# Vision transformer block: sigmoid attention, slot-routed experts, and final normalisation

A Trainium2 kernel in raw Bass, and a series of changes to it. Each change is traced through the code, then its result is given.

The first phase runs over 64 images of 196 tokens as a pipeline: in each step the tensor engine computes the scores of image b, finishes attention and the output projection of image b - 1, and projects images b + 1 and b + 2. It writes `ps_av`, `ps_x`, `ps_y` and `ps_z` in PSUM banks 4 to 7, and `ps_y` serves both `qk01` and `o_proj`. The scalar engine applies the sigmoid and evacuates projections, the vector engine splits queries and keys into parts and makes residual rows and statistics, and the sync engine moves data through DRAM. Later phases form slot logits, two softmaxes, expert layers, the combination and a last normalisation. Engines are ordered by semaphores, most of which count images or stages, and many buffers are doubled by the image's parity.

## The inputs

The reference program's inputs, by name, type and shape:

~~~text
x: float32 [64, 3, 224, 224]
L0_tok_Wp: float32 [192, 768]
L0_tok_bp: float32 [192]
L0_attn_bias: float32 []
L0_attn_Wq: float32 [192, 192]
L0_attn_bq: float32 [192]
L0_attn_Wk: float32 [192, 192]
L0_attn_bk: float32 [192]
L0_attn_Wv: float32 [192, 192]
L0_attn_bv: float32 [192]
L0_attn_Wo: float32 [192, 192]
L0_attn_bo: float32 [192]
L0_ffn_slots: float32 [64, 192]
L0_ffn_scale: float32 [64]
L0_ffn_fc1_weight: float32 [64, 192, 768]
L0_ffn_fc1_bias: float32 [64, 768]
L0_ffn_fc2_weight: float32 [64, 768, 192]
L0_ffn_fc2_bias: float32 [64, 192]
L0_ffn_norm_weight: float32 [192]
~~~

## The kernel

This version passes the check below. Parts that the changes do not touch are left out, as marked.

~~~python
from contextlib import ExitStack
from collections import namedtuple
import concourse.bass as bass
from concourse import mybir
F32 = mybir.dt.float32
BF16 = mybir.dt.bfloat16
ALU = mybir.AluOpType
ACT = mybir.ActivationFunctionType
AX_X = mybir.AxisListType.X
NB, NTOK, D = 64, 196, 192
PATCH = 768
HEADS, HD = 12, 16
NS, F = 64, 768
TT = 2
TP = NTOK // TT
KT = 2
KP = D // KT
PK = PATCH // 128
FK = F // 128
PAIRS = HEADS // 2
STRIPS = 4
MT = 3
HPT = HEADS // MT
PARTS = 3
Q_STACK, K_STACK = (0, 0, 0, 1, 1, 2), (0, 1, 2, 0, 1, 0)
STACK = len(Q_STACK) * HD
EPS = 1e-5
BANK = 512
SBUF_WORDS = 53200
NPAIR = NS // 2
At = namedtuple("At", "n half par")
def nxt(b):
    return At(b.n + 1, b.half + b.par % 2, (b.par + 1) % 2)
def prv(b):
    return At(b.n - 1, b.half - 1 + b.par % 2, (b.par + 1) % 2)
def at(n):
    return At(n, n // 2, n % 2)
def later(b, n):
    return not isinstance(b.n, int) or b.n >= n
def apart(engine, done, value):
    engine.wait_ge(done, value)
SLOTS_AT = 16
LCOEF_AT = 13
RING = 4
LOWEST = -3.4028234e38
Ringed = namedtuple("Ringed", "n half par turn ring")
def ringed(i, u):
    return Ringed(RING * i + u, 2 * i + u // 2, u % 2, i + u // RING, u % RING)
class Step:
    def __init__(self, i, u):
        self.i, self.u = i, u
    def has(self, lag):
        return not isinstance(self.i, int) or 0 <= RING * self.i + self.u - lag < NPAIR
    def back(self, lag):
        return ringed(self.i, self.u - lag)
def route(engine, step):
    for n in range(-1, 2 * RING):
        step(Step(n // RING, n % RING))
    with engine.Fori(2, NPAIR // RING - 1) as i:
        for u in range(RING):
            step(Step(i, u))
    for u in range(RING + 4):
        step(Step(NPAIR // RING - 1, u))
class Layout:
    def __init__(self, arena, start):
        self.arena, self.at = arena, start
    def take(self, parts, *dims):
        size = 1
        for d in dims:
# ... lines 70 to 77 left out
        return ap
    def take_bf16(self, parts, *dims):
        size = 1
        for d in dims:
            size *= d
        names = "abcde"[:len(dims)]
        kw = {n: d for n, d in zip(names, dims)}
        return self.take(parts, size // 2).bitcast(BF16).rearrange(
            f"p ({' '.join(names)}) -> p {' '.join(names)}", **kw)
def vit_tower(nc, x, wp, bp, attn_bias, wqk, bqk, wv, bv, wo, bo, slots, scale, w1, w2, b2,
              norm_w, norm_c, ident_d, out):
    qk_dram = nc.dram_tensor("qk_parts", (2, MT, PARTS, 128, NTOK), BF16, kind="Internal").ap()
    lc_dram = nc.dram_tensor("logit_coefficients", (NB, NTOK), F32, kind="Internal").ap()
    y2_dram = nc.dram_tensor("slot_outputs", (NPAIR, 2, NB, D), F32, kind="Internal").ap()
    with ExitStack() as ctx:
        def sem(name):
            return ctx.enter_context(nc.semaphore(name))
        arena = ctx.enter_context(nc.sbuf_tensor("arena", [128, SBUF_WORDS], F32))
        psum = ctx.enter_context(nc.psum_tensor("psum", [128, 8 * BANK], F32))
        def bank(i, n=1):
            return psum[:, i * BANK:(i + n) * BANK]
# ... lines 99 to 176 left out
        ps_av, ps_x, ps_y, ps_z = bank(4), bank(5), bank(6), bank(7)
        def tiles(b, p, n):
            return b[0:p, 0:2 * n].rearrange("p (t n) -> p t n", t=2)
        const_in = sem("const_in")
# ... lines 181 to 226 left out
        CONSTS = 16 * len(consts)
# ... lines 228 to 230 left out
        def _(sp):
            def load_x(b):
                sp.wait_ge(tok_done, b.n - 1)
                sp.dma_start(xs[b.par], x[bass.ds(b.n, 1)].rearrange("a p k n -> (a p) k n")
                             ).then_inc(x_in[b.par], 16)
            def restack(b, fresh=False):
                for w, made in ((0, qk01_parts), (1, qk2_parts)):
                    if w == 0 and not fresh:
                        sp.wait_ge(stack_in[b.par], 16 * 2 * len(Q_STACK) * b.half)
                    sp.wait_ge(made, b.n + 1)
                    sp.dma_start(qk_dram[b.par, (0, 2)[w]:(2, MT)[w]].rearrange("m c p n -> p (m c) n"),
                                 parts[w].rearrange("p m c n -> p (m c) n")).then_inc(parts_out[w], 16)
                if not fresh:
                    sp.wait_ge(sc_done, PAIRS * (b.n - 1))
# ... lines 245 to 251 left out
            for n in range(2):
                sp.dma_start(xs[n], x[n]).then_inc(x_in[n], 16)
                for tile, src in (consts[0:4] if n == 0 else consts[4:]):
                    sp.dma_start(tile, src).then_inc(const_in, 16)
            def step(b, more=True, fresh=False):
                if more:
                    load_x(nxt(nxt(b)))
                restack(b, fresh)
# ... lines 260 to 266 left out
            def load_w1(j):
                for half, used in enumerate((fc1_half, fc1_done)):
                    if later(j, 2):
                        sp.wait_ge(used, j.n - 1)
                    sp.dma_start(w1_s[j.par][:, half].rearrange("p s k f -> p s (k f)"),
                                 w1[bass.ds(2 * j.n, 2), half].rearrange("s p k f -> p s (k f)")
                                 ).then_inc(w1_in[j.par][half], 16)
            def load_w2(j):
                for half, used in enumerate((fc2_half, fc2_done)):
                    if later(j, 2):
                        sp.wait_ge(used, j.n - 1)
                    ks = slice(half * (FK // 2), (half + 1) * (FK // 2))
                    sp.dma_start(w2_s[j.par][:, :, ks, :].rearrange("p s k d -> p s (k d)"),
                                 w2[bass.ds(2 * j.n, 2), :, ks, :].rearrange("s p k d -> p s (k d)")
                                 ).then_inc(w2_in[j.par][half], 16)
            def store_y2(j):
                sp.wait_ge(y2_ready, j.n + 1)
                sp.dma_start(y2_dram[bass.ds(j.n, 1)].rearrange("a s b d -> (a s b) d"), y2o[j.par]
                             ).then_inc(y2_out[j.par], 16)
            def load_lc(p):
                if later(p, 2):
                    sp.wait_ge(zs_ready, p.n - 1)
                for u in range(2):
                    sp.dma_start(lcb[p.par][NS * u:NS * u + NS, :],
                                 lc_dram[bass.ds(2 * p.n + u, 1), :].to_broadcast([NS, NTOK])
                                 ).then_inc(lc_in[p.par], 16)
# ... lines 293 to 298 left out
            load_lc(at(1))
            with sp.Fori(1, NPAIR // 2) as i:
                load_lc(At(2 * i, i, 0))
                load_lc(At(2 * i + 1, i, 1))
# ... lines 303 to 308 left out
            load_w1(at(2))
            def step(j, w1_too=True):
                ahead = nxt(nxt(j))
                if w1_too:
                    load_w1(nxt(ahead))
                load_w2(ahead)
                store_y2(j)
            with sp.Fori(0, NPAIR // 2 - 2) as i:
                step(At(2 * i, i, 0))
                step(At(2 * i + 1, i, 1))
            step(at(NPAIR - 4))
            step(at(NPAIR - 3), w1_too=False)
            for n in (NPAIR - 2, NPAIR - 1):
                store_y2(at(n))
# ... lines 323 to 326 left out
            def load_y2(i):
                if later(i, RING):
                    sp.wait_ge(cm_done, i.n - RING + 1)
                for e in range(2):
                    sp.dma_start(y2s[i.ring][NS * e:NS * e + NS, :],
                                 y2_dram[:, :, bass.ds(2 * i.n + e, 1), :].rearrange("j s a d -> (j s a) d")
                                 ).then_inc(y2_in[i.ring], 16)
            for u in range(RING):
                load_y2(ringed(0, u))
            with sp.Fori(1, NPAIR // RING) as i:
                for u in range(RING):
                    load_y2(ringed(i, u))
            for s in out_done:
                sp.wait_ge(s, 16 * (NPAIR // RING))
        @block.tensor
        def _(pe):
            mm, tr = nc.tensor.matmul, nc.tensor.transpose
            def tok(b, part):
                if part == 0:
                    if b.par == 0:
                        for landed in x_in:
                            pe.wait_ge(landed, 16 * (b.half + 1))
                    if later(b, 2):
                        pe.wait_ge(v_ready, b.n)
                    elif b.n == 1:
                        pe.wait_ge(hT_ready, 1)
                        pe.wait_ge(next_ready, 1)
                if b.par == 0 and part == 0:
                    for k in range(PK):
                        for u in range(2):
                            mm(ps_x[64 * u:64 * u + 64, NTOK:2 * NTOK], wp_s[:, k, 128:D], xs[u][:, k, :],
                               start=k == 0, stop=k == PK - 1)
                ks = range(PK) if b.par == 0 else range(part * (PK // 2), (part + 1) * (PK // 2))
                if b.par == 1 or part == 1:
                    for k in ks:
                        last = mm(ps_x[:, 0:NTOK], wp_s[:, k, 0:128], xs[b.par][:, k, :],
                                  start=k == 0, stop=k == PK - 1)
                if part == 1:
                    last.then_inc(tok_done, 1)
            def qk_tiles(b, tiles_in, bankap, done):
                for i, m in enumerate(tiles_in):
                    for k in range(KT):
                        last = mm(bankap[:, i * NTOK:(i + 1) * NTOK], wqk_s[:, k, m * 128:(m + 1) * 128],
                                  hT[b.par][:, k, :], start=k == 0, stop=k == KT - 1)
                last.then_inc(done, 1)
            def qk01(b):
                pe.wait_ge(hT_ready, b.n + 1)
                if later(b, 3):
                    pe.wait_ge(r_ready, b.n - 2)
                elif b.n == 1:
                    pe.wait_ge(qk01_rest, 1)
                qk_tiles(b, (0, 1), ps_y, qk01_done)
            def qk2(b):
                if later(b, 2):
                    pe.wait_ge(hb_ready, b.n)
                elif b.n == 1:
                    pe.wait_ge(qk2_rest, 1)
                qk_tiles(b, (2,), ps_z, qk2_done)
            def by_token(lhs, w, bankap, done):
                o = tiles(bankap, TP, D)
                for t in range(TT):
                    for k in range(KT):
                        last = mm(o[:, t, :], lhs[:, k, t * TP:(t + 1) * TP], w[:, k, :],
                                  start=k == 0, stop=k == KT - 1)
                last.then_inc(done, 1)
            def values(b):
                pe.wait_ge(hT_ready, max(b.n + 1, 2) if isinstance(b.n, int) else b.n + 1)
                if b.par == 0:
                    pe.wait_ge(next_ready, b.half + 1)
                if not later(b, 2) and b.n == 1:
                    pe.wait_ge(v_ready, 1)
                by_token(hT[b.par], wv_s, ps_x, v_done)
            def h_transposed1(b):
                pe.wait_ge(qk2_rest, max(b.n + 1, 2) if isinstance(b.n, int) else b.n + 1)
                if not later(b, 2) and b.n == 1:
                    pe.wait_ge(hb_ready, 1)
                o = tiles(ps_z, TP, D)
                for t in range(TT):
                    for k in range(KT):
                        last = tr(o[:, t, k * KP:(k + 1) * KP], hT[b.par][:, k, t * TP:(t + 1) * TP],
                                  ident[0:KP, 0:KP])
                last.then_inc(tr_done, 1)
            def scores(b, g, first=False):
                if g == 0:
                    pe.wait_ge(stack_in[b.par], 16 * 2 * len(Q_STACK) * (b.half + 1))
                if not (first and g < 2):
                    pe.wait_ge(sig_done, 6 * b.n + g - 1)
                q_st, k_st = stacks[0][b.par], stacks[1][b.par]
                for a in range(2):
                    h = 2 * g + a
                    for t in range(TT):
                        last = mm(ps_sc[g % 2][0:TP, a, t * NTOK:(t + 1) * NTOK],
                                  k_st[:, h, t * TP:(t + 1) * TP], q_st[:, h, :],
                                  start=True, stop=True)
                last.then_inc(sc_done, 1)
            def attend(b, half, first=False):
                pe.wait_ge(sig_done, 6 * b.n + (4, 6)[half])
                if half == 0:
                    pe.wait_ge(v_ready, b.n + 1)
                    if not first:
                        pe.wait_ge(aT_ready, b.n)
                def strip(c, g, a, t, start, stop):
                    vt = vz[b.par][:, t, 4 * g + 2 * a:4 * g + 2 * a + 2, :]
                    return mm(ps_av[32 * c:32 * c + 32, half * NTOK:(half + 1) * NTOK],
                              vt.rearrange("p a f -> p (a f)"), sig[:, g, a, t, :], start=start, stop=stop)
                if half == 0:
                    for a in range(2):
                        for t in range(TT):
                            for c in range(STRIPS):
                                last = strip(c, c, a, t, a == 0 and t == 0, a == 1 and t == TT - 1)
                else:
                    for t in range(TT):
                        for c in range(STRIPS):
                            last = strip(c, STRIPS + c // 2, c % 2, t, t == 0, t == TT - 1)
                last.then_inc(av_done, 1)
            def o_proj(b):
                pe.wait_ge(aT_ready, b.n + 1)
                pe.wait_ge(qk01_rest, min(b.n + 3, NB) if isinstance(b.n, int) else b.n + 3)
                if isinstance(b.n, int) and b.n >= NB - 2:
                    pe.wait_ge(r_ready, b.n)
                by_token(aT, wo_s, ps_y, o_done)
            def step(b, first=False, project_next=True, value_next=True):
                ahead = nxt(nxt(b))
                scores(b, 0, first)
                if not first:
                    attend(prv(b), 1)
                if value_next:
                    values(nxt(b))
                scores(b, 1, first)
                if value_next:
                    h_transposed1(nxt(b))
                if project_next:
                    tok(ahead, 0)
                scores(b, 2)
                if project_next:
                    tok(ahead, 1)
                scores(b, 3)
                if not first:
                    o_proj(prv(b))
                scores(b, 4)
                attend(b, 0, first)
                scores(b, 5)
                if project_next:
                    qk01(ahead)
                    qk2(ahead)
            pe.wait_ge(const_in, CONSTS)
            for n in range(2):
                for part in range(2):
                    tok(at(n), part)
                qk01(at(n))
                qk2(at(n))
            values(at(0))
            h_transposed1(at(0))
            step(at(0), first=True)
            with pe.Fori(0, NB // 2 - 2) as i:
                step(At(2 * i + 1, i, 1))
                step(At(2 * i + 2, i + 1, 0))
            step(at(NB - 3))
            step(at(NB - 2), project_next=False)
            step(at(NB - 1), project_next=False, value_next=False)
            attend(at(NB - 1), 1)
            o_proj(at(NB - 1))
            pe.wait_ge(r_ready, NB)
            pe.wait_ge(hb_ready, NB)
            pe.wait_ge(tables_dve, LCOEF_AT)
# ... lines 492 to 497 left out
            def h_transposed(p):
# ... lines 499 to 502 left out
                for u in range(2):
                    o = tiles(bank(u), KP, NTOK)
                    for k in range(KT):
                        for t in range(TT):
# ... lines 507 to 509 left out
            def logits(p):
                pe.wait_ge(hT2_ready, p.n + 1)
                if later(p, 1):
                    pe.wait_ge(zs_ready, p.n)
                for k in range(KT):
                    for u in range(2):
                        last = mm(bank(2)[NS * u:NS * u + NS, 0:NTOK], slwT[:, k, :], hT2[p.par][:, u, k, :],
                                  start=k == 0, stop=k == KT - 1)
                last.then_inc(lg_done, 1)
            def logit_rows(p):
                pe.wait_ge(zs_ready, p.n + 1)
                if later(p, 1):
                    pe.wait_ge(zm_ready, p.n)
                for t in range(TT):
                    last = tr(bank(3)[0:TP, 2 * NS * t:2 * NS * (t + 1)], zs[p.par][:, t * TP:(t + 1) * TP], ident)
                last.then_inc(zr_done, 1)
# ... lines 526 to 547 left out
            def y_transposed(p):
                pe.wait_ge(ys_ready, p.n + 1)
                if later(p, 1):
                    pe.wait_ge(yT_ready, p.n)
                for k in range(KT):
                    last = tr(bank(7)[0:KP, 2 * NS * k:2 * NS * (k + 1)], ys[p.par][:, k * KP:(k + 1) * KP], ident)
                last.then_inc(yT_done, 1)
            def pe_step(s):
                for lag, stage in ((3, weights_transposed), (1, logits), (4, y_transposed), (3, slot_inputs),
                                   (0, h_transposed), (1, logit_rows)):
                    if s.has(lag):
                        stage(s.back(lag))
# ... lines 560 to 563 left out
            def fc1(j, fresh=False):
# ... lines 565 to 567 left out
                for half in range(2):
                    pe.wait_ge(w1_in[j.par][half], 16 * (j.half + 1))
                    for k in range(KT):
                        K = KP + 1 if k == KT - 1 else KP
# ... lines 572 to 577 left out
            def hidden_transposed(j):
                pe.wait_ge(hid_ready, j.n + 1)
                if later(j, 1):
                    pe.wait_ge(hidT_ready, j.n)
                for k in range(FK):
                    last = tr(bank(4, 2)[:, k * 128:(k + 1) * 128], hid[:, k * 128:(k + 1) * 128], ident)
                last.then_inc(hidT_done, 1)
            def fc2(j):
# ... lines 586 to 588 left out
                for half in range(2):
# ... lines 590 to 594 left out
                    last.then_inc((fc2_half, fc2_done)[half], 1)
            def expert(j, last=False, fresh=False):
                hidden_transposed(j)
                if not last:
                    fc1(nxt(j), fresh)
                fc2(j)
            fc1(at(0), fresh=True)
            expert(at(0), fresh=True)
            with pe.Fori(0, NPAIR // 2 - 1) as i:
                expert(At(2 * i + 1, i, 1))
                expert(At(2 * i + 2, i + 1, 0))
            expert(at(NPAIR - 1), last=True)
            def combine(i):
                pe.wait_ge(y2_biased, i.n + 1)
# ... lines 609 to 611 left out
                for t in range(TT):
                    for e in range(2):
                        last = mm(bank(2 * i.ring + e)[0:TP, t * D:(t + 1) * D],
                                  cst[i.ring][64 * e:64 * e + 64, t * TP:(t + 1) * TP],
                                  y2s[i.ring][64 * e:64 * e + 64, :], start=True, stop=True)
                last.then_inc(cm_done, 1)
            pe.wait_ge(hid_ready, NPAIR)
            pe.wait_ge(y2_ready, NPAIR)
            for u in range(RING):
                combine(ringed(0, u))
            with pe.Fori(1, NPAIR // RING) as i:
                for u in range(RING):
                    combine(ringed(i, u))
        @block.scalar
        def _(act):
            fn = nc.scalar.activation
            def sigmoid(b, g, first=False):
                act.wait_ge(sc_done, 6 * b.n + g + 1)
                if not first:
                    act.wait_ge(av_done, 2 * b.n + g // STRIPS - 1)
                fn(sig[:, g].rearrange("p a t n -> p a (t n)"), ps_sc[g % 2][0:TP, :, 0:TT * NTOK],
                   ACT.Sigmoid, bias=abias, scale=float(D) ** -0.5).then_inc(sig_done, 1)
            def h_out(b):
                act.wait_ge(tok_done, b.n + 1)
                if later(b, 2):
                    act.wait_ge(tr_done, b.n)
                moves = [(slice(0, KP), 0, slice(0, KP), 0), (slice(64, KP), 1, slice(KP, 128), 0)]
                if b.par == 0:
                    moves.append((slice(0, 64), 1, slice(0, 64), 1))
                for dst, tile, src, part in moves:
                    last = fn(hT[b.par][dst, tile, :], ps_x[src, part * NTOK:(part + 1) * NTOK], ACT.Identity,
                              bias=bp_c[src, part:part + 1])
                last.then_inc(hT_ready, 1)
            def attention_out(b, fresh=False):
                act.wait_ge(av_done, 2 * b.n + 2)
                if not fresh:
                    act.wait_ge(o_done, b.n)
                fn(aT, tiles(ps_av, 128, NTOK), ACT.Copy).then_inc(aT_ready, 1)
            def next_h_out(b):
                fn(hT[1][0:64, 1, :], ps_x[64:128, NTOK:2 * NTOK], ACT.Identity,
                   bias=bp_c[64:128, 1:2]).then_inc(next_ready, 1)
            def high_part(b, w):
                act.wait_ge((qk01_done, qk2_done)[w], b.n + 1)
                if later(b, 1):
                    act.wait_ge(parts_out[w], 16 * b.n)
                for i in range((2, 1)[w]):
                    m = 2 * w + i
                    last = fn(parts[w][:, i, 0, :], (ps_y, ps_z)[w][:, i * NTOK:(i + 1) * NTOK],
                              ACT.Identity, bias=bqk_c[:, m:m + 1])
                last.then_inc((qk01_high, qk2_high)[w], 1)
            def step(b, first=False, early=False, project_next=True):
                ahead = nxt(nxt(b))
                sigmoid(b, 0, first)
                if not first:
                    attention_out(prv(b), fresh=early)
                sigmoid(b, 1, first)
                sigmoid(b, 2, first)
                if project_next:
                    h_out(ahead)
                sigmoid(b, 3, first)
                if project_next and ahead.par == 0:
                    next_h_out(ahead)
                sigmoid(b, 4, first)
                sigmoid(b, 5, first)
                if project_next:
                    high_part(ahead, 0)
                    high_part(ahead, 1)
            act.wait_ge(const_in, CONSTS)
            for n in range(2):
                h_out(at(n))
                if n == 0:
                    next_h_out(at(n))
                high_part(at(n), 0)
                high_part(at(n), 1)
            step(at(0), first=True)
            step(at(1), early=True)
            step(at(2))
            with act.Fori(1, NB // 2 - 2) as i:
                step(At(2 * i + 1, i, 1))
                step(At(2 * i + 2, i + 1, 0))
            step(at(NB - 3))
            step(at(NB - 2), project_next=False)
            step(at(NB - 1), project_next=False)
            attention_out(at(NB - 1))
            act.wait_ge(tables_dve, 1)
            fn(lcoef, tmp, ACT.Sqrt).then_inc(tables_act, 1)
            act.wait_ge(tables_dve, 2)
            fn(slot_s[:, 1:2], slot_s[:, 0:1], ACT.Sqrt).then_inc(tables_act, 1)
            act.wait_ge(tables_dve, 7)
            fn(lcoef, tmp, ACT.Sqrt).then_inc(tables_act, 1)
            fn(ssu, ssu, ACT.Sqrt).then_inc(tables_act, 1)
            def normalise(p):
                if later(p, 4):
                    act.wait_ge(y_done, p.n - 3)
                    act.wait_ge(h1_kept, p.n - 3)
                for t in range(TT):
                    row = bass.ds(4 * p.n + t, 1)
                    last = fn(h1s[p.ring][:, 0, t, :], res[:, row, :].rearrange("p a d -> p (a d)"),
                              ACT.Identity, bias=nmr[:, row], scale=rstd[:, row])
                last.then_inc(h1_ready[0], 1)
            def hT2_out(p):
                act.wait_ge(hT2_done, p.n + 1)
                if later(p, 2):
                    act.wait_ge(lg_done, p.n - 1)
                fn(hT2[p.par].rearrange("p u k n -> p u (k n)"),
                   bank(0, 2).rearrange("p (u n) -> p u n", u=2)[0:KP, :, 0:KT * NTOK],
                   ACT.Identity).then_inc(hT2_ready, 1)
            def exp_slots(p):
                act.wait_ge(zm_ready, p.n + 1)
                fn(ez[p.par], ez[p.par], ACT.Exp).then_inc(ez_ready, 1)
            def exp_tokens(p):
                act.wait_ge(nmt_ready, p.n + 1)
                if later(p, 2):
                    act.wait_ge(d_done, p.n - 1)
                fn(pt[p.par], zs[p.par], ACT.Exp, bias=nmt[p.par], accum_out=zt[p.par]).then_inc(pt_ready, 1)
            def comb_out(p):
                act.wait_ge(e_done, p.n + 1)
                fn(comb[:, bass.ds(p.n, 1), :].rearrange("p a n -> p (a n)"),
                   bank(5)[:, 0:NTOK], ACT.Copy).then_inc(comb_ready, 1)
            def y_out(p):
                act.wait_ge(y_done, p.n + 1)
                if later(p, 2):
                    act.wait_ge(yT_done, p.n - 1)
                fn(ys[p.par], bank(6)[:, 0:D], ACT.Copy).then_inc(ys_ready, 1)
            def yT_out(p):
                act.wait_ge(yT_done, p.n + 1)
                for k in range(KT):
                    last = fn(yT[:, k, bass.ds(2 * p.n, 2), :].rearrange("p u s -> p (u s)"),
                              bank(7)[0:KP, 2 * NS * k:2 * NS * (k + 1)], ACT.Copy, scale=nw_c[:, k:k + 1])
                last.then_inc(yT_ready, 1)
            def act_step(s):
                for lag, stage in ((2, exp_slots), (3, comb_out), (4, yT_out), (1, exp_tokens), (3, y_out),
                                   (0, hT2_out), (-1, normalise)):
                    if s.has(lag):
                        stage(s.back(lag))
            act.wait_ge(slwT_ready, 1)
            route(act, act_step)
            def gelu(j):
                act.wait_ge(fc1_done, j.n + 1)
                if later(j, 1):
                    act.wait_ge(hidT_done, j.n)
                fn(hid.rearrange("p (h f) -> p h f", h=2),
                   bank(2 * j.par, 2).rearrange("p (h f) -> p h f", h=2)[:, :, 0:F // 2],
                   ACT.Gelu).then_inc(hid_ready, 1)
            gelu(at(0))
            with act.Fori(0, NPAIR // 2 - 1) as i:
                gelu(At(2 * i + 1, i, 1))
                gelu(At(2 * i + 2, i + 1, 0))
            gelu(at(NPAIR - 1))
            def root(i):
                act.wait_ge(mv4_ready, i.n + 1)
                fn(sd4[i.ring], mv4[i.ring][:, :, 1], ACT.Sqrt, bias=eps_c).then_inc(sd4_ready, 1)
            def final(i):
                act.wait_ge(nm4_ready, i.n + 1)
                if later(i, RING):
                    act.wait_ge(out_done[i.ring], 16 * i.turn)
                for t in range(4):
                    last = fn(ob[i.ring][:, t, :], rf[i.ring][:, t, :], ACT.Identity,
                              bias=nm4[i.ring][:, t:t + 1], scale=rs4[i.ring][:, t:t + 1])
                last.then_inc(ob_ready, 1)
                act.wait_ge(ob_ready, i.n + 1)
                act.dma_start(out_v[:, bass.ds(4 * i.n, 4), :], ob[i.ring]).then_inc(out_done[i.ring], 16)
# ... lines 774 to 786 left out
        def _(pool):
# ... lines 788 to 792 left out
            def keep_rows(b):
                pool.wait_ge(r_ready, b.n + 1)
                copy(res[:, bass.ds(2 * b.n, 2), :], rt[b.par]).then_inc(kept, 1)
                pool.wait_ge(mv_ready, b.n + 1)
                copy(mv[:, bass.ds(2 * b.n, 2), :], mvt[b.par]).then_inc(kept, 1)
                pool.wait_ge(ss_ready, b.n + 1)
                copy(ssu[:, bass.ds(2 * b.n, 2)], sst[b.par]).then_inc(kept, 1)
            with pool.Fori(0, NB // 2) as i:
                keep_rows(At(2 * i, i, 0))
                keep_rows(At(2 * i + 1, i, 1))
            with pool.Fori(0, NPAIR // RING) as i:
                for u in range(RING):
                    for s in h1_ready:
# ... lines 806 to 811 left out
            for n, y in enumerate(yst):
                nc.gpsimd.memset(y[KP:KP + 1], 1.0).then_inc(ones_set, 1)
                pool.wait_ge(ones_set, n + 1)
            def stage_y(j, fresh=False):
                if not fresh:
                    pool.wait_ge(fc1_done, j.n - 1)
                for k in range(KT):
                    last = copy(yst[j.par][0:KP, k], yT[:, k, :, bass.ds(2 * j.n, 2)].rearrange("p b s -> p s b"))
                last.then_inc(yst_ready, 1)
            stage_y(at(0), True)
            stage_y(at(1), True)
            with pool.Fori(1, NPAIR // 2) as i:
                stage_y(At(2 * i, i, 0))
                stage_y(At(2 * i + 1, i, 1))
            def stage_c(i):
                if later(i, RING):
                    pool.wait_ge(cm_done, i.n - RING + 1)
                copy(cst[i.ring], comb[:, bass.ds(i.n, 1), :].rearrange("p a n -> p (a n)")).then_inc(cst_ready, 1)
                pool.wait_ge(y2_in[i.ring], 32 * (i.turn + 1))
                nc.gpsimd.tensor_tensor(y2s[i.ring], y2s[i.ring], b2_s, ALU.add).then_inc(y2_biased, 1)
# ... lines 832 to 834 left out
            for u in range(RING):
                stage_c(ringed(0, u))
            with pool.Fori(1, NPAIR // RING) as i:
                for u in range(RING):
                    stage_c(ringed(i, u))
        @block.vector
        def _(dve):
            v = nc.vector
            def rests(b, w):
                done, ready = (qk01_high, qk2_high)[w], (qk01_rest, qk2_rest)[w]
                dve.wait_ge(done, b.n + 1)
                if later(b, 1):
                    dve.wait_ge((qk01_parts, qk2_parts)[w], b.n)
                for i in range((2, 1)[w]):
                    m = 2 * w + i
                    last = v.scalar_tensor_tensor(out=rest[w][:, i, :],
                                                  in0=(ps_y, ps_z)[w][:, i * NTOK:(i + 1) * NTOK],
                                                  scalar=bqk_c[:, m:m + 1], in1=parts[w][:, i, 0, :],
                                                  op0=ALU.add, op1=ALU.subtract)
                last.then_inc(ready, 1)
            def middle_part(b, w):
                dve.wait_ge((qk01_rest, qk2_rest)[w], b.n + 1)
                v.tensor_copy(parts[w][:, :, 1, :], rest[w]).then_inc((qk01_mid, qk2_mid)[w], 1)
            def low_part(b, w):
                dve.wait_ge((qk01_mid, qk2_mid)[w], b.n + 1)
                v.tensor_tensor(parts[w][:, :, 2, :], rest[w], parts[w][:, :, 1, :], ALU.subtract
                                ).then_inc((qk01_parts, qk2_parts)[w], 1)
            def v_out(b):
                dve.wait_ge(v_done, b.n + 1)
                if later(b, 2):
                    dve.wait_ge(av_done, 2 * b.n - 2)
                dst = vz[b.par].rearrange("p t (g a) f -> p (t g) a f", a=4)[:, :, 0:4:3, :]
                v.tensor_tensor(dst, ps_x[0:TP, 0:TT * D].rearrange("p (g a f) -> p g a f", a=2, f=HD),
                                bv_b.rearrange("p t (g a f) -> p (t g) a f", a=2, f=HD),
                                ALU.add).then_inc(v_ready, 1)
            def h_rows(b):
                dve.wait_ge(tr_done, b.n + 1)
                if later(b, 2):
                    dve.wait_ge(r_ready, b.n - 1)
                v.tensor_tensor(hb[b.par], tiles(ps_z, TP, D), bo_b, ALU.add).then_inc(hb_ready, 1)
            def residual(b, early=False):
                dve.wait_ge(o_done, b.n + 1)
                dve.wait_ge(hb_ready, b.n + 1)
                if not early:
                    dve.wait_ge(kept, 3 * b.n - 3)
                v.tensor_tensor(rt[b.par], tiles(ps_y, TP, D), hb[b.par], ALU.add).then_inc(r_ready, 1)
            def finish(b):
                dve.wait_ge(r_ready, b.n + 1)
                for t in range(TT):
                    last = v.bn_stats(st[:, t, :], rt[b.par][:, t, :])
                last.then_inc(st_ready, 1)
                apart(dve, vz_zero, 1)
                dve.wait_ge(st_ready, b.n + 1)
                for t in range(TT):
                    last = v.bn_aggr(mvt[b.par][:, t, :], st[:, t, :])
                last.then_inc(mv_ready, 1)
                dve.wait_ge(mv_ready, b.n + 1)
                for t in range(TT):
                    last = v.scalar_tensor_tensor(out=ut[:, t, :], in0=rt[b.par][:, t, :],
                                                  scalar=mvt[b.par][:, t, 0:1], in1=nw_b[:, t, :],
                                                  op0=ALU.subtract, op1=ALU.mult)
                last.then_inc(u_ready, 1)
                dve.wait_ge(u_ready, b.n + 1)
                for t in range(TT):
                    last = v.tensor_tensor_reduce(out=ut[:, t, :], in0=ut[:, t, :], in1=ut[:, t, :], scale=1.0,
                                                  scalar=0.0, op0=ALU.mult, op1=ALU.add,
                                                  accum_out=sst[b.par][:, t:t + 1])
                last.then_inc(ss_ready, 1)
                dve.wait_ge(ss_ready, b.n + 1)
            def make_parts(b, values=True):
                rests(b, 0)
                middle_part(b, 0)
                rests(b, 1)
                low_part(b, 0)
                middle_part(b, 1)
                if values:
                    v_out(b)
                low_part(b, 1)
            def step(b, first=False, early=False, project_next=True, value_next=True):
                if not first:
                    residual(prv(b), early=early)
                if value_next:
                    h_rows(nxt(b))
                if not first:
                    finish(prv(b))
                if project_next:
                    make_parts(nxt(nxt(b)))
            dve.wait_ge(const_in, CONSTS)
            dve.wait_ge(vz_zero, 1)
            for n in range(2):
                make_parts(at(n), values=False)
            v_out(at(0))
            h_rows(at(0))
            v_out(at(1))
            step(at(0), first=True)
            step(at(1), early=True)
            step(at(2), early=True)
            with dve.Fori(1, NB // 2 - 2) as i:
                step(At(2 * i + 1, i, 1))
                step(At(2 * i + 2, i + 1, 0))
            step(at(NB - 3))
            step(at(NB - 2), project_next=False)
            step(at(NB - 1), project_next=False, value_next=False)
            residual(at(NB - 1))
            finish(at(NB - 1))
            made = [0]
            def table(ins):
                made[0] += 1
                ins.then_inc(tables_dve, 1)
                dve.wait_ge(tables_dve, made[0])
            def rooted(n):
                dve.wait_ge(tables_act, n)
            dve.wait_ge(kept, 3 * NB)
            table(v.tensor_scalar(tmp, mv[:, :, 1], EPS, None, ALU.add))
            table(v.tensor_tensor_reduce(out=slot_sq, in0=slot_rows, in1=slot_rows, scale=1.0, scalar=0.0,
                                         op0=ALU.mult, op1=ALU.add, accum_out=slot_s[:, 0:1]))
# ... lines 951 to 986 left out
            def logits_waits(p):
                dve.wait_ge(lg_done, p.n + 1)
                dve.wait_ge(lc_in[p.par], 32 * p.half + 32)
                if later(p, 2):
                    dve.wait_ge(zr_done, p.n - 1)
                    dve.wait_ge(pt_ready, p.n - 1)
            def logits_out(p):
                v.tensor_tensor_reduce(out=zs[p.par], in0=bank(2)[:, 0:NTOK], in1=lcb[p.par], scale=1.0,
                                       scalar=LOWEST, op0=ALU.mult, op1=ALU.max,
                                       accum_out=mxt[p.par]).then_inc(zs_ready, 1)
                dve.wait_ge(zs_ready, p.n + 1)
                v.tensor_scalar(nmt[p.par], mxt[p.par], -1.0, None, ALU.mult).then_inc(nmt_ready, 1)
# ... lines 999 to 1017 left out
            def token_sum(p):
                dve.wait_ge(pt_ready, p.n + 1)
                v.reciprocal(rzt[p.par], zt[p.par]).then_inc(rzt_ready, 1)
            def over_tokens(p):
                dve.wait_ge(rzt_ready, p.n + 1)
                v.tensor_scalar(pt[p.par], pt[p.par], rzt[p.par], None, ALU.mult).then_inc(pn_ready, 1)
            def dispatch_rows(p):
                dve.wait_ge(d_done, p.n + 1)
                if later(p, 2):
                    dve.wait_ge(y_done, p.n - 1)
                factor = rms[:, bass.ds(4 * p.n, 4)].rearrange("p (u t) -> p t u", t=TT)
                v.tensor_tensor(dr[p.par], bank(4)[0:TP, 0:TT * 2 * NS].rearrange("p (t u s) -> p t u s", t=TT, s=NS),
                                factor.unsqueeze(3).to_broadcast([TP, TT, 2, NS]),
                                ALU.mult).then_inc(dr_ready, 1)
            def dve_step(s):
                for lag, stage in ((3, dispatch_rows), (1, logits_waits), (2, token_sum), (1, logits_out),
                                   (2, over_tokens), (2, over_slots),
                                   (-1, normalise), (1, slot_max)):
                    if s.has(lag):
                        stage(s.back(lag))
            route(dve, dve_step)
            def hidden_out(j):
                dve.wait_ge(hidT_done, j.n + 1)
                if later(j, 1):
                    dve.wait_ge(fc2_done, j.n)
                v.tensor_copy(hidT, bank(4, 2)[:, 0:F].rearrange("p (k n) -> p k n", k=FK)
                              ).then_inc(hidT_ready, 1)
            def y2_rows(j, fresh=False):
                dve.wait_ge(fc2_done, j.n + 1)
                if not fresh:
                    dve.wait_ge(y2_out[j.par], 16 * j.half)
                v.tensor_copy(y2o[j.par], bank(6)[:, 0:D]).then_inc(y2_ready, 1)
            def expert(j, fresh=False):
                hidden_out(j)
                y2_rows(j, fresh)
            expert(at(0), True)
            expert(at(1), True)
            with dve.Fori(1, NPAIR // 2) as i:
                expert(At(2 * i, i, 0))
                expert(At(2 * i + 1, i, 1))
            def pair(i, first=False, last=False):
                if not last:
                    dve.wait_ge(cm_done, i.n + 1)
# ... lines 1061 to 1092 left out
def kernel(**inputs):
# ... lines 1094 to 1097 left out
    side, p = a["x"].shape[2] // 16, 16
    def rows(w, tiles):
        return w.reshape(tiles, w.shape[0] // tiles, -1).transpose(1, 0, 2)
    def by_head(w):
        return w.reshape(-1, MT, 1, HPT, HD).transpose(0, 1, 2, 4, 3)
# ... lines 1103 to 1134 left out
    for name, arr in arrays.items():
        arr = np.ascontiguousarray(arr)
        feeds[f"in_{name}"] = arr
        aps.append(nc.dram_tensor(f"in_{name}", arr.shape, mybir.dt.from_np(arr.dtype), kind="ExternalInput").ap())
    out = nc.dram_tensor("out", (NB, NTOK, D), F32, kind="ExternalOutput").ap()
# ... lines 1140 to 1143 left out
~~~

## The check

Each version is built for the chip and then run in the instruction-level simulator with its race detector on. The run must end, and the outputs must be finite and agree with the reference within bounds. A version can fail by a data race (a PSUM bank conflict among them), a semaphore race, a deadlock, NaN or inf, wrong values, a read of memory that it has not written, or a refusal by the build. The simulator fills memory that was never written with NaN and refuses most reads of bytes that still belong to an earlier tile.

## Change 1, to the kernel above

~~~diff
--- before.py
+++ after.py
@@ -672,9 +672,10 @@
                 if project_next and ahead.par == 0:
                     next_h_out(ahead)
                 sigmoid(b, 4, first)
+                if project_next:
+                    high_part(ahead, 0)
                 sigmoid(b, 5, first)
                 if project_next:
-                    high_part(ahead, 0)
                     high_part(ahead, 1)
             act.wait_ge(const_in, CONSTS)
             for n in range(2):
@@ -684,9 +685,7 @@
                 high_part(at(n), 0)
                 high_part(at(n), 1)
             step(at(0), first=True)
-            step(at(1), early=True)
-            step(at(2))
-            with act.Fori(1, NB // 2 - 2) as i:
+            with act.Fori(0, NB // 2 - 2) as i:
                 step(At(2 * i + 1, i, 1))
                 step(At(2 * i + 2, i + 1, 0))
             step(at(NB - 3))
~~~

The change moves the scalar engine's `high_part(ahead, 0)` in front of `sigmoid(b, 5)` and folds its steps for images 1 and 2 into the loop, dropping `early=True`. Two things are to be checked: whether `qk01(ahead)` can raise `qk01_done` before `sigmoid(b, 5)` has run, and whether the loop's first pass gives `attention_out` an `o_done` wait that is met for image 0.

`high_part(ahead, 0)` waits for `qk01_done` at b + 3. On the tensor engine `qk01(ahead)` stands behind `scores(b, 5)`, which waits for `sig_done` at 6b + 4, that is `sigmoid(b, 3)`; `attend(b, 0)` asks for the same count and for `aT_ready` at b. `qk01(ahead)` itself waits for `hT_ready` at b + 3, from `h_out(ahead)` before `sigmoid(b, 3)`, and from image 3 on for `r_ready` at b, from `residual(b - 1)`, fed by `o_proj(b - 1)` earlier in the step. The other wait of `high_part(ahead, 0)`, `parts_out[0]` at 16(b + 2), comes from `restack(b + 1)`, fed by `low_part(b + 1, 0)` after the scalar engine's `high_part` calls for image b + 1, which stand before this step. None needs `sigmoid(b, 5)`, so no circle closes. Its consumers still count it: `attend(b, 1)` and `scores(b + 1, 1)` wait for 6b + 6.

The first pass has `At(1, 0, 1)`, and `prv` gives image 0. `attention_out` then waits for `av_done` at 2 and `o_done` at 0, which a fresh semaphore meets; no earlier `o_proj` reads `aT`. The second step is `At(2, 1, 0)`, equal to `at(2)`, with `o_done` at 1. Thirty passes cover images 1 to 60, and 61 to 63 follow outside. For `ahead` 3 and 4, `later` is true in either form, so `h_out` and `high_part` keep their waits.

Verdict: it passes the check.

Result: the version passed the check.

## Change 2, on top of change 1

~~~diff
--- before.py
+++ after.py
@@ -350,7 +350,6 @@
                         pe.wait_ge(v_ready, b.n)
                     elif b.n == 1:
                         pe.wait_ge(hT_ready, 1)
-                        pe.wait_ge(next_ready, 1)
                 if b.par == 0 and part == 0:
                     for k in range(PK):
                         for u in range(2):
@@ -391,8 +390,6 @@
                 last.then_inc(done, 1)
             def values(b):
                 pe.wait_ge(hT_ready, max(b.n + 1, 2) if isinstance(b.n, int) else b.n + 1)
-                if b.par == 0:
-                    pe.wait_ge(next_ready, b.half + 1)
                 if not later(b, 2) and b.n == 1:
                     pe.wait_ge(v_ready, 1)
                 by_token(hT[b.par], wv_s, ps_x, v_done)
@@ -442,8 +439,6 @@
             def o_proj(b):
                 pe.wait_ge(aT_ready, b.n + 1)
                 pe.wait_ge(qk01_rest, min(b.n + 3, NB) if isinstance(b.n, int) else b.n + 3)
-                if isinstance(b.n, int) and b.n >= NB - 2:
-                    pe.wait_ge(r_ready, b.n)
                 by_token(aT, wo_s, ps_y, o_done)
             def step(b, first=False, project_next=True, value_next=True):
                 ahead = nxt(nxt(b))
@@ -465,9 +460,10 @@
                     o_proj(prv(b))
                 scores(b, 4)
                 attend(b, 0, first)
+                if project_next:
+                    qk01(ahead)
                 scores(b, 5)
                 if project_next:
-                    qk01(ahead)
                     qk2(ahead)
             pe.wait_ge(const_in, CONSTS)
             for n in range(2):
@@ -672,10 +668,9 @@
                 if project_next and ahead.par == 0:
                     next_h_out(ahead)
                 sigmoid(b, 4, first)
+                sigmoid(b, 5, first)
                 if project_next:
                     high_part(ahead, 0)
-                sigmoid(b, 5, first)
-                if project_next:
                     high_part(ahead, 1)
             act.wait_ge(const_in, CONSTS)
             for n in range(2):
@@ -691,7 +686,6 @@
             step(at(NB - 3))
             step(at(NB - 2), project_next=False)
             step(at(NB - 1), project_next=False)
-            attention_out(at(NB - 1))
             act.wait_ge(tables_dve, 1)
             fn(lcoef, tmp, ACT.Sqrt).then_inc(tables_act, 1)
             act.wait_ge(tables_dve, 2)
@@ -868,16 +862,18 @@
                                 ALU.add).then_inc(v_ready, 1)
             def h_rows(b):
                 dve.wait_ge(tr_done, b.n + 1)
-                if later(b, 2):
-                    dve.wait_ge(r_ready, b.n - 1)
                 v.tensor_tensor(hb[b.par], tiles(ps_z, TP, D), bo_b, ALU.add).then_inc(hb_ready, 1)
-            def residual(b, early=False):
+            def attention_out(b, first=False):
+                dve.wait_ge(av_done, 2 * b.n + 2)
+                if not first:
+                    dve.wait_ge(o_done, b.n)
+                v.tensor_copy(aT, tiles(ps_av, 128, NTOK)).then_inc(aT_ready, 1)
+            def finish(b, early=False):
                 dve.wait_ge(o_done, b.n + 1)
                 dve.wait_ge(hb_ready, b.n + 1)
                 if not early:
                     dve.wait_ge(kept, 3 * b.n - 3)
                 v.tensor_tensor(rt[b.par], tiles(ps_y, TP, D), hb[b.par], ALU.add).then_inc(r_ready, 1)
-            def finish(b):
                 dve.wait_ge(r_ready, b.n + 1)
                 for t in range(TT):
                     last = v.bn_stats(st[:, t, :], rt[b.par][:, t, :])
@@ -900,31 +896,30 @@
                                                   accum_out=sst[b.par][:, t:t + 1])
                 last.then_inc(ss_ready, 1)
                 dve.wait_ge(ss_ready, b.n + 1)
-            def make_parts(b, values=True):
-                rests(b, 0)
-                middle_part(b, 0)
-                rests(b, 1)
-                low_part(b, 0)
-                middle_part(b, 1)
-                if values:
-                    v_out(b)
-                low_part(b, 1)
             def step(b, first=False, early=False, project_next=True, value_next=True):
                 if not first:
-                    residual(prv(b), early=early)
+                    attention_out(prv(b), first=early and b.n == 1)
+                if value_next:
+                    v_out(nxt(b))
+                if not first:
+                    finish(prv(b), early=early)
                 if value_next:
                     h_rows(nxt(b))
-                if not first:
-                    finish(prv(b))
                 if project_next:
-                    make_parts(nxt(nxt(b)))
+                    ahead = nxt(nxt(b))
+                    for w in range(2):
+                        rests(ahead, w)
+                    for w in range(2):
+                        low_part(ahead, w)
             dve.wait_ge(const_in, CONSTS)
             dve.wait_ge(vz_zero, 1)
             for n in range(2):
-                make_parts(at(n), values=False)
+                rests(at(n), 0)
+                rests(at(n), 1)
+                low_part(at(n), 0)
+                low_part(at(n), 1)
             v_out(at(0))
             h_rows(at(0))
-            v_out(at(1))
             step(at(0), first=True)
             step(at(1), early=True)
             step(at(2), early=True)
@@ -934,7 +929,7 @@
             step(at(NB - 3))
             step(at(NB - 2), project_next=False)
             step(at(NB - 1), project_next=False, value_next=False)
-            residual(at(NB - 1))
+            attention_out(at(NB - 1))
             finish(at(NB - 1))
             made = [0]
             def table(ins):
~~~

The change adds an `attention_out` on the vector engine, reorders its step and `high_part`, issues `qk01` earlier, replaces `make_parts` with direct calls and deletes several waits. Two things are to be checked: whether each image's `aT` is written, and `aT_ready` raised, exactly once, and whether every `low_part` has its `qk01_mid` or `qk2_mid` increment and a written middle slice of `parts`.

The scalar engine's `step` still calls `attention_out(prv(b), fresh=early)`; only its call for image 63 is deleted. For images 0 to 62 both engines would therefore write `aT` and raise `aT_ready`. With `make_parts` gone no call of `middle_part` is left, so nothing raises `qk01_mid` or writes the middle slice. The vector engine stops for good at `low_part(at(0), 0)`, waiting for `qk01_mid` at 1, and never reaches its own `attention_out`.

The tensor engine needs none of that for its first instructions: `tok(at(0), part)`, `qk01(at(0))`, `qk2(at(0))`, then `tok(at(1), 0)`, whose only wait is now `hT_ready` at 1. The scalar engine raises it on the third move of `h_out(at(0))`. `next_h_out(at(0))` comes after and reads `ps_x[64:128, NTOK:2 * NTOK]`, while `tok(at(1), 0)` writes `ps_x[:, 0:NTOK]`; `next_ready` is no longer asked for.

The columns are disjoint, but the Trainium skill's page "PSUM — Partial Sum Buffer" states that two engines on one bank and quadrant collide even so. This unordered pair in bank 5 is met before the stalled vector engine can leave the machine idle.

Verdict: it fails with a data race.

Result: the version failed with a data race.

~~~text
PsumBankConflict: PSUM bank conflict (core 0): PE WRITE(psum) and the earlier Activation READ(psum) both use PSUM bank 5, partitions 64-95, and nothing orders them: the earlier instruction is Activation instruction #4 and engine PE is only synchronized with Activation instructions through #3. Two engines may not access one 2048-byte PSUM bank within the same 32-partition quadrant at the same time, reads included and whether or not their bytes overlap (here partitions 64-127 on Activation and 0-127 on PE): the bank is one single-ported RAM per partition and the hardware does not arbitrate. On trn2 the NEFF runs to completion and NRT reports TRAINIUM_NC_ERROR_TYPE_PSUM_COLLISION (NRT_EXEC_COMPLETED_WITH_ERR, code 1004), a colliding read can return corrupted data and a colliding Activation or DVE write is mostly dropped; measured for every pairing of a PE write, an Activation read or write and a DVE read or write in one block, clean across quadrants and across banks. Order the two with a semaphore wait, or put them on different banks. (neuron-cc's scheduler fences such pairs, in a pass concourse does not run; Tile serializes the accesses to each PSUM bank.)
[cut]
~~~

## Change 3, on top of change 1

~~~diff
--- before.py
+++ after.py
@@ -442,8 +442,6 @@
             def o_proj(b):
                 pe.wait_ge(aT_ready, b.n + 1)
                 pe.wait_ge(qk01_rest, min(b.n + 3, NB) if isinstance(b.n, int) else b.n + 3)
-                if isinstance(b.n, int) and b.n >= NB - 2:
-                    pe.wait_ge(r_ready, b.n)
                 by_token(aT, wo_s, ps_y, o_done)
             def step(b, first=False, project_next=True, value_next=True):
                 ahead = nxt(nxt(b))
@@ -465,9 +463,10 @@
                     o_proj(prv(b))
                 scores(b, 4)
                 attend(b, 0, first)
+                if project_next:
+                    qk01(ahead)
                 scores(b, 5)
                 if project_next:
-                    qk01(ahead)
                     qk2(ahead)
             pe.wait_ge(const_in, CONSTS)
             for n in range(2):
@@ -691,7 +690,6 @@
             step(at(NB - 3))
             step(at(NB - 2), project_next=False)
             step(at(NB - 1), project_next=False)
-            attention_out(at(NB - 1))
             act.wait_ge(tables_dve, 1)
             fn(lcoef, tmp, ACT.Sqrt).then_inc(tables_act, 1)
             act.wait_ge(tables_dve, 2)
@@ -851,11 +849,11 @@
                                                   scalar=bqk_c[:, m:m + 1], in1=parts[w][:, i, 0, :],
                                                   op0=ALU.add, op1=ALU.subtract)
                 last.then_inc(ready, 1)
-            def middle_part(b, w):
+            def lower_parts(b, w):
+                mid = (qk01_mid, qk2_mid)[w]
                 dve.wait_ge((qk01_rest, qk2_rest)[w], b.n + 1)
-                v.tensor_copy(parts[w][:, :, 1, :], rest[w]).then_inc((qk01_mid, qk2_mid)[w], 1)
-            def low_part(b, w):
-                dve.wait_ge((qk01_mid, qk2_mid)[w], b.n + 1)
+                v.tensor_copy(parts[w][:, :, 1, :], rest[w]).then_inc(mid, 1)
+                dve.wait_ge(mid, b.n + 1)
                 v.tensor_tensor(parts[w][:, :, 2, :], rest[w], parts[w][:, :, 1, :], ALU.subtract
                                 ).then_inc((qk01_parts, qk2_parts)[w], 1)
             def v_out(b):
@@ -868,9 +866,12 @@
                                 ALU.add).then_inc(v_ready, 1)
             def h_rows(b):
                 dve.wait_ge(tr_done, b.n + 1)
-                if later(b, 2):
-                    dve.wait_ge(r_ready, b.n - 1)
                 v.tensor_tensor(hb[b.par], tiles(ps_z, TP, D), bo_b, ALU.add).then_inc(hb_ready, 1)
+            def attention_out(b, first=False):
+                dve.wait_ge(av_done, 2 * b.n + 2)
+                if not first:
+                    dve.wait_ge(o_done, b.n)
+                v.tensor_copy(aT, tiles(ps_av, 128, NTOK)).then_inc(aT_ready, 1)
             def residual(b, early=False):
                 dve.wait_ge(o_done, b.n + 1)
                 dve.wait_ge(hb_ready, b.n + 1)
@@ -900,16 +901,11 @@
                                                   accum_out=sst[b.par][:, t:t + 1])
                 last.then_inc(ss_ready, 1)
                 dve.wait_ge(ss_ready, b.n + 1)
-            def make_parts(b, values=True):
-                rests(b, 0)
-                middle_part(b, 0)
-                rests(b, 1)
-                low_part(b, 0)
-                middle_part(b, 1)
-                if values:
-                    v_out(b)
-                low_part(b, 1)
             def step(b, first=False, early=False, project_next=True, value_next=True):
+                if not first:
+                    attention_out(prv(b), first=early and b.n == 1)
+                if value_next:
+                    v_out(nxt(b))
                 if not first:
                     residual(prv(b), early=early)
                 if value_next:
@@ -917,14 +913,18 @@
                 if not first:
                     finish(prv(b))
                 if project_next:
-                    make_parts(nxt(nxt(b)))
+                    ahead = nxt(nxt(b))
+                    for w in range(2):
+                        rests(ahead, w)
+                        lower_parts(ahead, w)
             dve.wait_ge(const_in, CONSTS)
             dve.wait_ge(vz_zero, 1)
             for n in range(2):
-                make_parts(at(n), values=False)
+                for w in range(2):
+                    rests(at(n), w)
+                    lower_parts(at(n), w)
             v_out(at(0))
             h_rows(at(0))
-            v_out(at(1))
             step(at(0), first=True)
             step(at(1), early=True)
             step(at(2), early=True)
@@ -934,6 +934,7 @@
             step(at(NB - 3))
             step(at(NB - 2), project_next=False)
             step(at(NB - 1), project_next=False, value_next=False)
+            attention_out(at(NB - 1))
             residual(at(NB - 1))
             finish(at(NB - 1))
             made = [0]
~~~

The change adds an `attention_out` on the vector engine, merges the part helpers into `lower_parts`, moves `v_out` into the following step behind `attention_out`, issues `qk01` earlier and deletes `r_ready` waits in `o_proj` and `h_rows`. Two things are to be checked: whether `h_rows` writes `hb` only after `residual` has finished reading that buffer, and whether each image's `aT` is written, and `aT_ready` raised, exactly once.

`hb` has one buffer per parity. In the vector engine's `step(at(1))`, `residual(at(0))` reads `hb[0]` and `h_rows(at(2))` then writes it. The deleted line asked for `r_ready` at 1 between them; the remaining wait, `tr_done` at 3, comes from `h_transposed1` of image 2, which asks for no residual. The write is unordered, a fault for the race detector. `attention_out(prv(b), first=early and b.n == 1)` stands in front of both in that step, so it is met first.

The scalar engine's `step` keeps its own `attention_out(prv(b), fresh=early)` for images 0 to 62, and the vector engine now has one for all 64. That makes 127 increments of `aT_ready` and two writers of `aT`. For image 0 the vector call has `first` true and waits only for `av_done` at 2. The scalar call waits for `av_done` at 2 and `o_done` at 0, which is met at once.

The increment of `attend(at(0), 1)` releases both, and no line orders one after the other. Both read `ps_av`, bank 4, on all 128 partitions. The Trainium skill's page "PSUM — Partial Sum Buffer" counts reads against reads as a collision, and both write the same `aT`.

Verdict: it fails with a data race.

Result: the version failed with a data race.

~~~text
PsumBankConflict: PSUM bank conflict (core 0): DVE READ(psum) and the earlier Activation READ(psum) both use PSUM bank 4, partitions 0-31, and nothing orders them: the earlier instruction is Activation instruction #27 and engine DVE is only synchronized with Activation instructions through #25. Two engines may not access one 2048-byte PSUM bank within the same 32-partition quadrant at the same time, reads included and whether or not their bytes overlap (here partitions 0-127 on Activation and 0-127 on DVE): the bank is one single-ported RAM per partition and the hardware does not arbitrate. On trn2 the NEFF runs to completion and NRT reports TRAINIUM_NC_ERROR_TYPE_PSUM_COLLISION (NRT_EXEC_COMPLETED_WITH_ERR, code 1004), a colliding read can return corrupted data and a colliding Activation or DVE write is mostly dropped; measured for every pairing of a PE write, an Activation read or write and a DVE read or write in one block, clean across quadrants and across banks. Order the two with a semaphore wait, or put them on different banks. (neuron-cc's scheduler fences such pairs, in a pass concourse does not run; Tile serializes the accesses to each PSUM bank.)
[cut]
~~~

## Change 4, on top of change 1

~~~diff
--- before.py
+++ after.py
@@ -442,8 +442,6 @@
             def o_proj(b):
                 pe.wait_ge(aT_ready, b.n + 1)
                 pe.wait_ge(qk01_rest, min(b.n + 3, NB) if isinstance(b.n, int) else b.n + 3)
-                if isinstance(b.n, int) and b.n >= NB - 2:
-                    pe.wait_ge(r_ready, b.n)
                 by_token(aT, wo_s, ps_y, o_done)
             def step(b, first=False, project_next=True, value_next=True):
                 ahead = nxt(nxt(b))
@@ -465,9 +463,10 @@
                     o_proj(prv(b))
                 scores(b, 4)
                 attend(b, 0, first)
+                if project_next:
+                    qk01(ahead)
                 scores(b, 5)
                 if project_next:
-                    qk01(ahead)
                     qk2(ahead)
             pe.wait_ge(const_in, CONSTS)
             for n in range(2):
@@ -642,11 +641,6 @@
                     last = fn(hT[b.par][dst, tile, :], ps_x[src, part * NTOK:(part + 1) * NTOK], ACT.Identity,
                               bias=bp_c[src, part:part + 1])
                 last.then_inc(hT_ready, 1)
-            def attention_out(b, fresh=False):
-                act.wait_ge(av_done, 2 * b.n + 2)
-                if not fresh:
-                    act.wait_ge(o_done, b.n)
-                fn(aT, tiles(ps_av, 128, NTOK), ACT.Copy).then_inc(aT_ready, 1)
             def next_h_out(b):
                 fn(hT[1][0:64, 1, :], ps_x[64:128, NTOK:2 * NTOK], ACT.Identity,
                    bias=bp_c[64:128, 1:2]).then_inc(next_ready, 1)
@@ -659,13 +653,10 @@
                     last = fn(parts[w][:, i, 0, :], (ps_y, ps_z)[w][:, i * NTOK:(i + 1) * NTOK],
                               ACT.Identity, bias=bqk_c[:, m:m + 1])
                 last.then_inc((qk01_high, qk2_high)[w], 1)
-            def step(b, first=False, early=False, project_next=True):
+            def step(b, first=False, project_next=True):
                 ahead = nxt(nxt(b))
-                sigmoid(b, 0, first)
-                if not first:
-                    attention_out(prv(b), fresh=early)
-                sigmoid(b, 1, first)
-                sigmoid(b, 2, first)
+                for g in range(3):
+                    sigmoid(b, g, first)
                 if project_next:
                     h_out(ahead)
                 sigmoid(b, 3, first)
@@ -691,7 +682,6 @@
             step(at(NB - 3))
             step(at(NB - 2), project_next=False)
             step(at(NB - 1), project_next=False)
-            attention_out(at(NB - 1))
             act.wait_ge(tables_dve, 1)
             fn(lcoef, tmp, ACT.Sqrt).then_inc(tables_act, 1)
             act.wait_ge(tables_dve, 2)
@@ -851,11 +841,11 @@
                                                   scalar=bqk_c[:, m:m + 1], in1=parts[w][:, i, 0, :],
                                                   op0=ALU.add, op1=ALU.subtract)
                 last.then_inc(ready, 1)
-            def middle_part(b, w):
+            def lower_parts(b, w):
+                mid = (qk01_mid, qk2_mid)[w]
                 dve.wait_ge((qk01_rest, qk2_rest)[w], b.n + 1)
-                v.tensor_copy(parts[w][:, :, 1, :], rest[w]).then_inc((qk01_mid, qk2_mid)[w], 1)
-            def low_part(b, w):
-                dve.wait_ge((qk01_mid, qk2_mid)[w], b.n + 1)
+                v.tensor_copy(parts[w][:, :, 1, :], rest[w]).then_inc(mid, 1)
+                dve.wait_ge(mid, b.n + 1)
                 v.tensor_tensor(parts[w][:, :, 2, :], rest[w], parts[w][:, :, 1, :], ALU.subtract
                                 ).then_inc((qk01_parts, qk2_parts)[w], 1)
             def v_out(b):
@@ -868,9 +858,12 @@
                                 ALU.add).then_inc(v_ready, 1)
             def h_rows(b):
                 dve.wait_ge(tr_done, b.n + 1)
-                if later(b, 2):
-                    dve.wait_ge(r_ready, b.n - 1)
                 v.tensor_tensor(hb[b.par], tiles(ps_z, TP, D), bo_b, ALU.add).then_inc(hb_ready, 1)
+            def attention_out(b, first=False):
+                dve.wait_ge(av_done, 2 * b.n + 2)
+                if not first:
+                    dve.wait_ge(o_done, b.n)
+                v.tensor_copy(aT, tiles(ps_av, 128, NTOK)).then_inc(aT_ready, 1)
             def residual(b, early=False):
                 dve.wait_ge(o_done, b.n + 1)
                 dve.wait_ge(hb_ready, b.n + 1)
@@ -900,16 +893,11 @@
                                                   accum_out=sst[b.par][:, t:t + 1])
                 last.then_inc(ss_ready, 1)
                 dve.wait_ge(ss_ready, b.n + 1)
-            def make_parts(b, values=True):
-                rests(b, 0)
-                middle_part(b, 0)
-                rests(b, 1)
-                low_part(b, 0)
-                middle_part(b, 1)
-                if values:
-                    v_out(b)
-                low_part(b, 1)
             def step(b, first=False, early=False, project_next=True, value_next=True):
+                if not first:
+                    attention_out(prv(b), first=early and b.n == 1)
+                if value_next:
+                    v_out(nxt(b))
                 if not first:
                     residual(prv(b), early=early)
                 if value_next:
@@ -917,14 +905,18 @@
                 if not first:
                     finish(prv(b))
                 if project_next:
-                    make_parts(nxt(nxt(b)))
+                    ahead = nxt(nxt(b))
+                    for w in range(2):
+                        rests(ahead, w)
+                        lower_parts(ahead, w)
             dve.wait_ge(const_in, CONSTS)
             dve.wait_ge(vz_zero, 1)
             for n in range(2):
-                make_parts(at(n), values=False)
+                for w in range(2):
+                    rests(at(n), w)
+                    lower_parts(at(n), w)
             v_out(at(0))
             h_rows(at(0))
-            v_out(at(1))
             step(at(0), first=True)
             step(at(1), early=True)
             step(at(2), early=True)
@@ -934,6 +926,7 @@
             step(at(NB - 3))
             step(at(NB - 2), project_next=False)
             step(at(NB - 1), project_next=False, value_next=False)
+            attention_out(at(NB - 1))
             residual(at(NB - 1))
             finish(at(NB - 1))
             made = [0]
~~~

The change moves `attention_out` from the scalar to the vector engine, merges the part helpers into `lower_parts`, moves `v_out` into the following step behind `attention_out`, issues `qk01` earlier and deletes `r_ready` waits in `o_proj` and `h_rows`. Two things are to be checked: whether `aT_ready` orders the last `o_proj` writes of `ps_y` after the previous `residual`, and whether `h_rows` overwrites `hb` only after `residual` has finished reading it.

`o_proj(62)` waits for `aT_ready` at 63, which the vector engine's `attention_out(62)` raises in its `step(63)`. The step before issued `residual(61)` and then `finish(61)`, which begins with `dve.wait_ge(r_ready, b.n + 1)` at 62. `attention_out(62)` is therefore issued after `residual(61)` has read `ps_y`. For image 63, `finish(62)` stands in the same way before `attention_out(at(NB - 1))`. The last two writes of `ps_y` are ordered.

`hb[b.par]` has two buffers, so images 0 and 2 share one. In `step(at(1))`, `residual(at(0))` reads `hb[0]`, and the next instruction, `h_rows(at(2))`, writes it. Its one wait is `tr_done` at 3, from `h_transposed1` of image 2, which goes back to `qk2_rest` at 3 and so to `rests` in `step(at(0))`. The vector engine asks for `r_ready` at 1 only afterwards, in `finish(at(0))`. No semaphore orders the write after the read.

The Trainium skill's page "VectorE: DVE Perf Modes" reports stale data between two instructions of the engine for a read after write and names no such case for a write after a read, so the rule broken here is the race detector's.

Verdict: it fails with a data race.

Result: the version failed with a data race.

~~~text
RaceCondition: Single-core race (core 0)
WRITE(arena) without proper synchronization with prior op READ(arena) which is DVE instruction #28, but this WRITE is only synchronized with DVE instructions through #27.
Prior Instruction I-3403 : DVE TensorTensor wait:S[hb_ready]>=1 out=[dt.float32@arena_set+48534:[[53200, 98], [1, 384]]] in=[dt.float32@psum_set+3072:[[4096, 98], [1, 384]], dt.float32@arena_set+46614:[[53200, 98], [1, 384]]] op=AluOpType.add  update:S[r_ready]++1
Current Instruction I-3405 : DVE TensorTensor wait:S[tr_done]>=3 out=[dt.float32@arena_set+46614:[[53200, 98], [1, 384]]] in=[dt.float32@psum_set+3584:[[4096, 98], [1, 384]], dt.float32@arena_set+47766:[[53200, 98], [1, 384]]] op=AluOpType.add  update:S[hb_ready]++1
~~~
